# A change to a kernel

A Trainium2 kernel in raw Bass. Each change is traced through the code before it is run; then its result is given, and at the end why.

## The inputs

From the reference program:

~~~python
kernel_name = 'mk_gnn_ffn_d2_gnn_r16_cf9c41'
~~~

The reference program's inputs, by name, type and shape:

~~~text
x: float32 [625, 768]
src: int32 [10000]
dst: int32 [10000]
edge_type_34: int32 [10000]
L0_gnn_W1: float32 [768, 768]
L0_gnn_a_src1: float32 [8, 96]
L0_gnn_a_dst1: float32 [8, 96]
L0_gnn_b1: float32 [768]
L0_gnn_W2: float32 [768, 768]
L0_gnn_a_src2: float32 [1, 768]
L0_gnn_a_dst2: float32 [1, 768]
L0_gnn_b2: float32 [768]
L0_ffn_v_w: float32 [768]
L0_ffn_v_b: float32 []
L0_ffn_gate_w: float32 [768, 8]
L0_ffn_gate_b: float32 [8]
L0_ffn_w1: float32 [8, 768, 192]
L0_ffn_b1: float32 [8, 192]
L0_ffn_w2: float32 [8, 192, 768]
L0_ffn_b2: float32 [8, 768]
L0_ffn_out_w: float32 [2, 768]
L0_ffn_out_b: float32 [768]
L0_ffn_bk_scale: float32 [768]
L1_gnn_W_rel: float32 [34, 768, 768]
L1_gnn_W_root: float32 [768, 768]
L1_gnn_b_rgcn: float32 [768]
L1_gnn_W_gcn: float32 [768, 768]
L1_gnn_b_gcn: float32 [768]
L1_ffn_Wr: float32 [768, 8]
L1_ffn_w1: float32 [8, 768, 192]
L1_ffn_w3: float32 [8, 768, 192]
L1_ffn_w2: float32 [8, 192, 768]
L1_ffn_s1: float32 [768, 192]
L1_ffn_s3: float32 [768, 192]
L1_ffn_s2: float32 [192, 768]
~~~

## The kernel

This version passes the check below. Parts that the changes do not touch are left out, as marked.

~~~python
import concourse.bass as bass
from concourse import mybir
from contextlib import ExitStack, contextmanager
N, D = 625, 768
P = 125
T = N // P
K = D // 128
EDGES = 10000
EP = 125
ET = EDGES // EP
REL = 34
HEADS, HC = 8, D // 8
NE, F = 8, 192
FF = NE * F
FK = FF // 128
CAP = 196
# ... lines 17 to 20 left out
RT = 2
# ... lines 22 to 24 left out
FEW = 4
# ... lines 26 to 42 left out
MANY = -(-EDGES * MORE // ((RT + MORE - 1) * 128 + 1))
HALF = D // 2
BANK = 512
EPS = 1e-5
STAGES = [
    ("rows", [0, 0, 0, 1]), ("turn1", [0, 0, 3, 3]), ("relations_of", [1, 0, 0, 0]), ("ranks", [0, 1, 0, 0]),
    ("w1", [0, 0, 3, 2]), ("mask", [3, 2, 0, 0]), ("heads1", [HEADS - 1, HEADS, HEADS, HEADS]),
    ("last_sums", [0, 2, 0, 2]), ("turn_w2", [3, 3, 2, 2]), ("heads2", [3, 2, 1, 3]),
    ("turn3", [0, 3, 2, 0]), ("route1", [0, 0, 1, 3]), ("lists", [0, 0, 2, 0]), ("inner1", [6, 6, 0, 0]),
# ... lines 52 to 58 stand in the diff
RING = 3
# ... lines 60 to 65 stand in the diff
    return i * (2 * per) + (b * per + more)
TURN_W2 = [("turn", 0)] + [job for t in range(1, T) for job in (("turn", t), ("product", t - 1))] + [("product", T - 1)]
XT_TURNED = [0, K, K + T, K + 2 * T, K + 3 * T, 2 * K + 3 * T]
BEFORE, _n = {}, [0, 0, 0, 0]
for _name, _jobs in STAGES:
    BEFORE[_name] = list(_n)
# ... lines 72 to 75 left out
TW = P + P % 2
# ... lines 77 to 110 left out
    def sync(self):
        self.eng.wait_ge(self.own, self.n if self.extra is None else self.n + self.extra)
    def but(self, last):
        self.eng.wait_ge(self.own, self.n - last if self.extra is None else self.n - last + self.extra)
    def do(self, ins):
        self(ins)
        self.sync()
# ... lines 118 to 126 left out
def build(nc, x, src, dst, etype, w):
    f32, f32r, bf16 = mybir.dt.float32, mybir.dt.float32r, mybir.dt.bfloat16
    i32, u32, i16 = mybir.dt.int32, mybir.dt.uint32, mybir.dt.int16
    ALU, ACT, AX = mybir.AluOpType, mybir.ActivationFunctionType, mybir.AxisListType
    out = w["out"]
    z_dram = nc.dram_tensor("z_dram", [FIRST + MANY * 128, D], f32).ap()
# ... lines 133 to 139 stand in the diff
    mat_dram = nc.dram_tensor("mat_dram", [BC, 16], f32).ap()
    rho_dram = nc.dram_tensor("rho_dram", [BC, 4], f32).ap()
    green_dram = nc.dram_tensor("green_dram", [2, N], f32).ap()
    ctx = ExitStack()
    with ctx:
        def sb(name, shape, dt=f32, where=ctx):
            return where.enter_context(nc.sbuf_tensor(name, shape, dt))
        def sem(name):
            return ctx.enter_context(nc.semaphore(name))
        x_res = sb("x_res", [P, T, D])
        with ExitStack() as under:
            xn_all = sb("xn", [128, T, D], f32, under)
        xT_lo = sb("xT_lo", [128, T, K, 128], f32r)
# ... lines 153 to 160 left out
        xT_hi = sb("xT_hi", [128, T, K, TW], f32r)
# ... lines 162 to 165 left out
        ident = sb("ident", [128, 128])
# ... lines 167 to 173 left out
        comb1 = sb("comb1", [P, T, NE])
# ... lines 175 to 206 left out
        def slot(q):
            return PS[:, q * 2 * BANK:(q + 1) * 2 * BANK]
        full = [sem(f"slot{q}_full") for q in range(4)]
# ... lines 210 to 240 left out
        whole_ready, z_begun, z_filled = sem("whole_ready"), sem("z_begun"), sem("z_filled")
        ld_shared, ld_w13, ld_w2e = sem("ld_shared"), [sem(f"ld_w13_{b}") for b in range(RING)], [sem(f"ld_w2_{b}") for b in range(RING)]
        inlist2_ready, rows2_ready = sem("inlist2_ready"), sem("rows2_ready")
# ... lines 244 to 249 stand in the diff
        m_gathered, m_stored, m_split_lo = sem("m_gathered"), sem("m_stored"), sem("m_split_lo")
        m_loaded = [sem("m_loaded0"), sem("m_loaded1")]
        act_more, dve_more, pe_more = sem("act_more"), sem("dve_more"), sem("pe_more")
# ... lines 253 to 290 left out
                before = sb("before", [P, P], f32, edges)
# ... lines 292 to 303 left out
        with g:
# ... lines 305 to 312 left out
            S = sb("S", [BC, BC + 2, 8], f32, g)
# ... lines 314 to 329 left out
            w1_parts = [[sb(f"w1_{part}_{b}", [128, K, 128], f32r, g) for part in ("hi", "lo")] for b in range(SETS)]
            gate_parts = [sb(f"gate_{part}", [128, K, NE + 1], f32r, g) for part in ("hi", "lo")]
# ... lines 332 to 357 left out
        with late:
# ... lines 359 to 364 left out
            pre = sb("pre", [128, SHARED + OWN13 + 2 * OWN2], f32, late)
# ... lines 366 to 369 left out
            w13 = [pre[:, SHARED:SHARED + OWN13].rearrange("p (k f) -> p k f", k=K)]
            s2, w2e_0 = (pre[0:rows, SHARED + OWN13 + n * OWN2:SHARED + OWN13 + (n + 1) * OWN2].rearrange("p (c d) -> p c d", c=2)
                         for n, rows in enumerate((HC, 128)))
# ... lines 373 to 398 left out
            w13 += [wroot[:, :, :].rearrange("p k d -> p (k d)")[:, b * K * 2 * F:(b + 1) * K * 2 * F].rearrange("p (k f) -> p k f", k=K)
                    for b in range(2)]
            fx = [sb(f"fx{b}", [128, D], f32, g) for b in range(4)]
            fxT = [sb(f"fxT{b}", [128, K, CAP], f32, g) for b in range(2)]
            gate = [tail[:, b * 2 * CAP:(b + 1) * 2 * CAP].rearrange("p (c n) -> p c n", c=2) for b in range(2)]
            hidden = [sb(f"hidden{b}", [128, 2, CAP], f32, g) for b in range(2)]
# ... lines 405 to 408 left out
            inlist2 = [sb(f"inlist2_{b}", [P, T, RT * 128], bf16, g) for b in range(4)]
# ... lines 410 to 414 left out
            ysel = sb("ysel", [P, T, NE], f32, g)
            yrow = sb("yrow", [128, 2, T], u32, g)
            yw_all = sb("yw", [128, 2, T], f32, g)
# ... lines 418 to 426 stand in the diff
            low, high = ((0, REL - 1), (RT, RT + MORE - 1))[what]
            return eng.value_load(more_at[0:1, what, first:MANY][:, bass.ds(m, 1)], min_val=low, max_val=high)
        def number_of(eng, number, most):
# ... lines 430 to 441 left out
        psT = lambda q: slot(q)[:, 0:T * 128].rearrange("p (t c) -> p t c", c=128)
# ... lines 443 to 456 left out
        def _(sp):
# ... lines 458 to 460 left out
            sp.dma_start(x_res[:, :, :], x.rearrange("(t p) d -> p t d", p=P)).then_inc(ld_x, 16)
# ... lines 462 to 482 left out
            with sp.If(total > FEW):
                for n in range(FEW, MANY, FEW):
                    rows = min(FEW, MANY - n) * 128
                    sp.dma_start(z_dram[FIRST + n * 128:FIRST + n * 128 + rows, :], x[0:rows, :]).then_inc(z_begun, 16)
# ... lines 487 to 584 left out
            def load_w13(e, b, signal):
                for first, n, of in ((0, 0, slice(0, F)), (F, 1, slice(128, F)), (256, 1, slice(0, 128))):
                    sp.dma_start(w13[b][:, :, first:first + of.stop - of.start], v13[n][e, :, :, of]).then_inc(signal, 16)
# ... lines 588 to 601 left out
            for e in range(RING, NE):
                sp.wait_ge(inner_full, SH + 3 * (e - RING + 1))
                load_w13(e, e % RING, ld_w13[e % RING])
                sp.wait_ge(outer_full, SH + RT * (e - RING + 1))
                load_w2e(e, e % RING)
            for t in range(T):
                sp.wait_ge(tile_done, t + 1)
                for first, end in ((0, EVEN), (EVEN, P)):
                    sp.dma_start(out[t * P + first:t * P + end, :], x_res[first:end, t, :]).then_inc(out_stored, 16)
            sp.wait_ge(out_stored, 32 * T)
        @block.gpsimd
        def _(pool):
# ... lines 614 to 650 left out
            step(pool.tensor_tensor(ga, ga, in_group, ALU.subtract))
# ... lines 652 to 657 left out
            step(pool.tensor_tensor(rec[:, :, 2], dstf[:, :], gb[:, 0, :], ALU.subtract))
# ... lines 659 to 671 left out
            with step.turns(ET // AHEAD, 3) as j:
                step.do(pool.tensor_copy(idxb[:, :, :], cidx[:, :, bass.ds(j * AHEAD, AHEAD)]))
                pool.sem_inc(begun, 1)
                for n in range(AHEAD):
                    pool.indirect_dma_start(evwb[:, n:n + 1], None, inv_dram,
                                            bass.IndirectOffsetOnAxis(ap=idxb[:, 0, n:n + 1], axis=0)).then_inc(evw_loaded, 16)
                    pool.indirect_dma_start(zidxb[:, n:n + 1], None, zrow_dram,
# ... lines 679 to 687 left out
            def scatter_records(first, n):
# ... lines 689 to 691 left out
                for k in range(n):
                    pool.indirect_dma_start(edge_dram, bass.IndirectOffsetOnAxis(ap=idxb2[:, k:k + 1], axis=0), recb[:, k, :], None,
# ... lines 694 to 700 left out
            def gather_x(b, k, tiles=RT):
                pool.wait_ge(rows_ready, 2 * k + b + 1)
                pool.sem_inc(begun, 1)
                for j in range(tiles):
                    pool.indirect_dma_start(xg[b][j][:, :], None, xn_dram,
# ... lines 706 to 720 left out
            def further_gather(m):
                pool.wait_ge(dve_more, m * 11 + 8)
                pool.sem_inc(begun, 1)
                pool.indirect_dma_start(xg[0][0][:, :], None, xn_dram,
# ... lines 725 to 728 left out
            def gather_z(z_rows):
                pool.wait_ge(layer_done, 3)
                with pool.Fori(0, ET // 4) as j:
                    for b in range(4):
                        pool.wait_ge(idx_used, j * 4 + b + 1)
                        pool.sem_inc(begun, 1)
                        pool.indirect_dma_start(zg[b][0:EP, :], None, z_rows,
                                                bass.IndirectOffsetOnAxis(ap=zib[b][:, :], axis=0)).then_inc(gathered[b], 16)
            def gather_groups(z_rows):
                pool.wait_ge(layer_done, 3)
                for q in range(T * GT):
                    if q >= ZRING:
                        pool.wait_ge(msg_ready, q - ZRING + 1)
                    pool.indirect_dma_start(zrows[q % ZRING], None, z_rows,
                                            bass.IndirectOffsetOnAxis(ap=grow[:, q:q + 1], axis=0)).then_inc(gathered[q % ZRING], 16)
            for gather, rows in ((gather_z, "all"), (gather_groups, "fit")):
                with (pool.If(largest > GE) if rows == "all" else pool.Else()):
                    if rows == "fit":
# ... lines 747 to 757 left out
            for e in range(NE):
                pool.wait_ge(rows2_ready, e + 1)
                for j in range(RT):
                    k = e * RT + j
                    if k >= 4:
                        pool.wait_ge(turned, k - 3)
                    b = k % 4
                    pool.indirect_dma_start(fx[b][0:HT, :], None, xn_dram,
# ... lines 766 to 777 stand in the diff
        @block.scalar
        def _(act):
            step = Track(act, act_step)
            def evict(stage, q, k, dst_ap, src_ap, signal=None):
                act.wait_ge(full[q], BEFORE[stage][q] + k + 1)
                ins = act.activation(dst_ap, src_ap, ACT.Copy)
# ... lines 784 to 791 left out
            def sides(q):
                return slot(q).rearrange("p (b c) -> p b c", c=BANK)[0:P, :, 0:HALF]
            def unpack_high(n):
                act.wait_ge(onehots_used, ROUND[n + 1])
                step(act.activation(limb[n][:, :, :], packed(n)[:, :, REL:PK], ACT.Copy, bias=UNPACK_BIAS, scale=1.0 / PACK))
                step.do(act.activation(rel_high[n][:, :], packed_relations(n), ACT.Copy, bias=UNPACK_BIAS, scale=1.0 / PACK))
# ... lines 798 to 801 left out
            for k in range(K):
                q = 2 + k % 2
                evict("turn1", q, k // 2, xT[:, k, :].rearrange("p (t c) -> p t c", c=P), psT(q)[:, :, 0:P], xT_ready)
# ... lines 805 to 815 left out
            def exps1(b, h):
                if not isinstance(h, int) or h >= 2:
                    act.wait_ge(full[3], h + BEFORE["heads1"][3])
                for t in range(T):
                    for q, to, bias in ((1, e1[b], al[:, t, 0, bass.ds(h, 1)]), (2, e2[b], al_low[:, t, bass.ds(h, 1)])):
                        if t == 0:
                            act.wait_ge(full[q], h + BEFORE["heads1"][q] + 1)
                        ins = act.activation(to[:, t, :].rearrange("p (t c) -> p t c", c=P), psT(q)[0:P, :, 0:P],
# ... lines 824 to 830 left out
            def exps2(g):
# ... lines 832 to 834 left out
                for t in range(T):
                    for side, to, bias in ((0, e1[0], al[:, t, 0, 0:1]), (1, e2[0], al_low[:, t, 0:1])):
                        of = slot(q)[0:P, side * BANK:side * BANK + (i1 - i0) * 128].rearrange("p (i c) -> p i c", c=128)
                        step(act.activation(to[:, t, i0 * P:i1 * P].rearrange("p (i c) -> p i c", c=P), of[:, :, 0:P],
# ... lines 839 to 842 left out
            def head_scaled(b, h):
                act.wait_ge(sums_ready, h + 1)
                o = slot(3)[0:P, b * BANK:b * BANK + T * (HC + 1)].rearrange("p (t c) -> p t c", c=HC + 1)
                for t in range(T):
                    step(act.activation(xn[:, t, bass.ds(h * HC, HC)], o[:, t, 0:HC], ACT.Copy, scale=smax[:, 3 + b, t:t + 1]))
# ... lines 848 to 872 left out
            def w1_high(to, raw_part):
                step.do(act.activation(to, raw_part, ACT.Copy))
# ... lines 875 to 1003 left out
            def further_tile(m):
                mine = Track(act, act_more)
                mine.extra = m * 4
                for half in range(2):
                    act.wait_ge(m_loaded[half], m * 16 + 16)
                    mine.do(act.activation(whi[0][:, half * KH:(half + 1) * KH, :],
                                           raw[:, half * KH:(half + 1) * KH, :], ACT.Copy))
                act.wait_ge(pe_more, m * 3 + 2)
                mine.do(act.activation(xhi[0][0][:, :, :], columns_of(0), ACT.Copy))
                act.wait_ge(pe_more, m * 3 + 3)
                act.wait_ge(m_stored, m * 16 + 16)
                mine.do(act.activation(zb[0][0].rearrange("p (b c) -> p b c", b=2),
                                       slot(2).rearrange("p (b c) -> p b c", c=BANK)[:, :, 0:HALF], ACT.Copy))
# ... lines 1017 to 1024 left out
            def high(i, b, z):
                act.wait_ge(gathered[z], i * 16 + 16)
                act.wait_ge(hot_ready, i * 4 + z + 1)
                step.do(act.activation(mhi[b][0:EP, :], zg[z][0:EP, :], ACT.Copy, scale=gtmp[:, z:z + 1]))
                act.sem_inc(msg_hi, 1)
            def tile_high(n):
                q, k = MSG_SLOT[n]
                act.wait_ge(full[q], BEFORE["messages"][q] + k + 1)
                act.activation(h1_hi[:, n, :].rearrange("p (b c) -> p b c", b=2), sides(q), ACT.Copy, scale=dinv[:, n:n + 1]).then_inc(msg_hi, 1)
# ... lines 1034 to 1038 left out
            with act.Else():
                act.wait_ge(graph_ready, 1)
                for q in range(T * GT):
# ... lines 1042 to 1044 left out
                    act.activation(mhi[q % 4][:, :], zrows[q % ZRING], ACT.Copy, scale=grec[:, q, 1:2]).then_inc(msg_hi, 1)
                    if q in WHOLE_AT:
                        t = WHOLE_AT.index(q)
                        act.activation(cnt_whole[:, t, 0:HALF_N + HALF_MM], counts[:, t, 0:HALF_N + HALF_MM], ACT.Copy).then_inc(whole_ready, 1)
# ... lines 1049 to 1056 left out
            for k in range(0, K, 2):
                act.activation(gcn_hi[:, k:k + 2, :], wgcn[:, k:k + 2, :], ACT.Copy).then_inc(split_hi, 1)
            for k, (q, n) in enumerate(GCN_SUM):
                act.wait_ge(full[q], BEFORE["gcn_sum"][q] + n + 1)
                act.activation(in_halves(sum_hi, k), halves_of(q), ACT.Copy).then_inc(xT_ready, 1)
            for t, (q, n) in enumerate(TURN6):
                root(var_ready, STD_BEFORE[4] + t + 1, rstd[:, t:t + 1], t5[:, 0, t:t + 1])
                evict("turn6", q, n, xT[:, :, t * P:(t + 1) * P], columns2(q)[:, :, 0:P], xT_ready)
            def take_x(n, j):
                act.wait_ge(turned, n * RT + j + 1)
                step.do(act.activation(fxT[n % 2][:, :, j * HT:(j + 1) * HT], columns2(0)[:, :, 0:HT], ACT.Copy))
                act.sem_inc(x_taken, 1)
            def y_out(n, j):
                act.wait_ge(outer_full, SH + n * RT + j + 1)
                if n > 0:
                    act.wait_ge(y_stored[j], 16 * n)
                step.do(act.activation(yb[j][0:HT, :].rearrange("p (b c) -> p b c", b=2),
                                       slot(2)[0:HT, :].rearrange("p (b c) -> p b c", c=BANK)[:, :, 0:HALF], ACT.Copy))
# ... lines 1075 to 1080 stand in the diff
                act.sem_inc(srow_ready, 1)
            def expert_gates(n):
                act.wait_ge(inner_full, SH + 3 * n + 1)
                step.do(act.activation(gate[n % 2][0:F - 128, 1, :], slot(1)[0:F - 128, 0:CAP], ACT.Silu))
                act.sem_inc(gate_ready, 1)
                act.wait_ge(inner_full, SH + 3 * n + 2)
                step.do(act.activation(gate[n % 2][:, 0, :], slot(1)[:, BANK:BANK + CAP], ACT.Silu))
# ... lines 1088 to 1092 left out
            def shared_turned(t):
                act.wait_ge(h_turned, t + 1)
                if t >= 2:
                    act.wait_ge(outer_full, t - 1)
                step.do(act.activation(hhT[t % 2][:, :, 0:P], slot(3)[0:HC, BANK + 256:2 * BANK].rearrange("p (c n) -> p c n", c=2)[:, :, 0:P], ACT.Copy))
# ... lines 1098 to 1111 left out
            for j in range(RT):
                take_x(0, j)
            for n in range(NE):
                expert_gates(n)
                if n < 2:
                    if n == 1:
                        score_row(4)
                    for j in range(RT):
                        y_out(n, j)
                        take_x(n + 1, j)
                    score_row(3 if n == 0 else n + SPREAD_AHEAD)
# ... lines 1123 to 1133 stand in the diff
            step = Track(dve, dve_step)
            do = step.do
            def tt(o, a, b, op):
                return dve.tensor_tensor(o, a, b, op)
# ... lines 1138 to 1141 left out
            def norm_steps(n, source):
                for t in range(T):
                    for s in range(2):
                        step(dve.bn_stats(stats[:, t, s, :], source[:, t, s * HALF:(s + 1) * HALF]))
# ... lines 1146 to 1155 left out
                for t in range(T):
                    do(ts(xn[:, t, :], source[:, t, :], mv[:, t, 0:1], rstd[:, t:t + 1], ALU.subtract, ALU.mult))
                    dve.sem_inc(xn_ready, 1)
                    yield
            def norm_tile(n, source, t):
                for s in range(2):
                    step(dve.bn_stats(stats[:, t, s, :], source[:, t, s * HALF:(s + 1) * HALF]))
# ... lines 1163 to 1168 left out
                do(ts(xn[:, t, :], source[:, t, :], mv[:, t, 0:1], rstd[:, t:t + 1], ALU.subtract, ALU.mult))
# ... lines 1170 to 1229 left out
            first_norm = norm_steps(1, x_res)
            for j in range(ET):
# ... lines 1232 to 1237 left out
                if j == ET - 2 * K + AHEAD - 1:
                    dve.wait_ge(full[3], BEFORE["rows"][3] + 1)
# ... lines 1240 to 1320 left out
            def rows(q, b, n=RT):
# ... lines 1322 to 1356 left out
            def shift_steps(b, h):
# ... lines 1358 to 1365 left out
                dve.scalar_tensor_tensor(rcol[b][:, :, 1], target, 0.2, smax[:, 2, :], ALU.mult, ALU.subtract).then_inc(r_ready, 1)
# ... lines 1367 to 1431 left out
            of, tile_n = smore[:, :, :], iota16[0:1, 0:MANY]
# ... lines 1433 to 1726 left out
            for c in range(PARTED):
                dve.wait_ge(xhi_ready, c + 1)
                tt(h_low[:, c, PARTED_FROM * P:N], hT[:, c, PARTED_FROM * P:N], h_high[:, c, :].bitcast(f32),
                   ALU.subtract).then_inc(xlo_ready, 1)
                dve.wait_ge(split_hi, FK + 2 + c)
                dve.wait_ge(used, c + 1)
                tt(w2_low[:, c, :], fw2[:, c, :], w2_high[c].bitcast(f32), ALU.subtract).then_inc(split_lo, 1)
# ... lines 1734 to 1739 left out
            for t in range(T):
                q = t % 4
                dve.wait_ge(full[q], BEFORE["outer1"][q] + t // 4 + 1)
                xr = x_res[:, t, :].rearrange("p (b c) -> p b c", b=2)
# ... lines 1744 to 1874 left out
            with dve.Else():
                last_step, step.n = step.n, first_step
                def h1_out(n):
                    q, k = MSG_SLOT[n]
                    dve.wait_ge(msg_hi, T * GT + T if n == T - 1 else (n + 1) * GT + TILE_AT + 1 + n + 1)
                    do(dve.scalar_tensor_tensor(h1_lo[:, n, :].rearrange("p (b c) -> p b c", b=2),
                                                slot(q).rearrange("p (b c) -> p b c", c=BANK)[0:P, :, 0:HALF], dinv[:, n:n + 1],
                                                h1_hi[:, n, :].bitcast(f32).rearrange("p (b c) -> p b c", b=2), ALU.mult, ALU.subtract))
                    free_slot(q)
                    dve.sem_inc(h1_ready, 1)
                for q in range(T * GT):
# ... lines 1886 to 1889 left out
                    dve.scalar_tensor_tensor(mlo[q % 4][:, :], zrows[q % ZRING], grec[:, q, 1:2], mhi[q % 4][:, :].bitcast(f32),
                                             ALU.mult, ALU.subtract).then_inc(msg_ready, 1)
# ... lines 1892 to 1897 left out
            for k in range(0, K, 2):
                dve.wait_ge(split_hi, 2 * REL + SPLITS1 + k // 2 + 1)
                tt(gcn_lo[:, k:k + 2, :], wgcn[:, k:k + 2, :], gcn_hi[:, k:k + 2, :].bitcast(f32), ALU.subtract).then_inc(split_lo, 1)
            for k, (q, n) in enumerate(GCN_SUM):
                dve.wait_ge(xT_ready, XT_TURNED[4] + k + 1)
                do(tt(in_halves(sum_lo, k), halves_of(q), in_halves(sum_hi, k).bitcast(f32), ALU.subtract))
                free_slot(q)
                dve.sem_inc(xlo_ready, 1)
            for t, (q, n) in enumerate(GCN_W):
                dve.wait_ge(full[q], BEFORE["gcn_w"][q] + n + 1)
                xr = x_res[:, t, :].rearrange("p (b c) -> p b c", b=2)
                do(dve.scalar_tensor_tensor(xr, slot(q).rearrange("p (b c) -> p b c", c=BANK)[0:P, :, 0:HALF],
                                            dinv[:, t:t + 1], xr, ALU.mult, ALU.add))
                free_slot(q)
                do(tt(x_res[:, t, :], x_res[:, t, :], gbrow[:, :], ALU.add))
                if t == T - 1:
                    dve.sem_inc(layer_done, 1)
                norm_tile(4, x_res, t)
# ... lines 1916 to 1923 left out
            dve.wait_ge(full[3], BEFORE["slot3"][3] + 1)
            do(dve.tensor_copy(small[:, 2, LOGITS_WITH:T, :], slot(3)[0:P, 0:(T - LOGITS_WITH) * NE].rearrange("p (t e) -> p t e", e=NE)))
            route(2, None, False)
            score, lower, higher = small[:, 7, :, :], small[:, 4, :, :], small[:, 6, :, :]
            above, level, tied, place_row = (small[:, i, :, :] for i in (8, 9, 10, 11))
            do(dve.scalar_tensor_tensor(score, asg[:, :, :], -1.0, comb1[:, :, :], ALU.add, ALU.add))
# ... lines 1930 to 1933 left out
            def add_shared(t):
                dve.wait_ge(outer_full, t + 1)
                xr = x_res[:, t, :].rearrange("p (b c) -> p b c", b=2)
                do(tt(xr, slot(SHARED_SLOT[t]).rearrange("p (b c) -> p b c", c=BANK)[0:P, :, 0:HALF], xr, ALU.add))
                dve.sem_inc(outer_taken, 1)
            def rank(e, first, end):
                row = srow[e % 2]
                if first == 0:
                    dve.wait_ge(srow_ready, e + 1)
# ... lines 1943 to 1949 left out
            def placed(e):
# ... lines 1951 to 1953 left out
                do(dve.scalar_tensor_tensor(chosen, above[:, :, e], float(CAP), asg[:, :, e], ALU.is_lt, ALU.mult))
# ... lines 1955 to 1958 left out
                for t in range(T):
                    step(dve.tensor_scalar(inlist2[e % 4][:, t, 0:CAP], iota16[:, 0:CAP], poscol[:, t:t + 1], None, ALU.is_equal))
                step.sync()
                dve.sem_inc(inlist2_ready, 1)
            def rows2(e):
                dve.wait_ge(places_full, e + 1)
                L = slot(0)[0:HT, PLACES:PLACES + 2 * RT].rearrange("p (j c) -> p j c", c=2)
                do(dve.tensor_copy(node[0:HT, :], L[:, :, 0]))
                do(dve.scalar_tensor_tensor(xrow2[0:HT, e, :], L[:, :, 1], 128.0, node[0:HT, :], ALU.mult, ALU.add))
                dve.sem_inc(rows2_ready, 1)
            def hidden_rest(n):
                dve.wait_ge(gate_ready, SH + 2 * n + 1)
                do(tt(hidden[n % 2][0:F - 128, 1, :], gate[n % 2][0:F - 128, 1, :], slot(1)[F - 128:128, 0:CAP], ALU.mult))
            def hidden_first(n):
                dve.wait_ge(gate_ready, SH + 2 * n + 2)
# ... lines 1974 to 1984 stand in the diff
                for c, hot in enumerate((lower, higher)):
                    do(tt(ysel[:, :, :], yrow_f[:, :, :], hot, ALU.mult))
                    do(dve.tensor_reduce(yw[:, c, :], ysel[:, :, :], AX.X, ALU.add))
                do(dve.tensor_copy(yrow[:, :, :], yw_all[:, :, :]))
                dve.sem_inc(yrow_ready, 1)
                do(ts(above, above, float(CAP), None, ALU.is_lt))
                do(tt(comb1[:, :, :], comb1[:, :, :], above, ALU.mult))
                for c, hot in enumerate((lower, higher)):
                    do(tt(ysel[:, :, :], comb1[:, :, :], hot, ALU.mult))
                    do(dve.tensor_reduce(yw[:, c, :], ysel[:, :, :], AX.X, ALU.add))
# ... lines 1995 to 2022 left out
            rank(3, 3, T)
            placed(3)
            rank(4, 0, 3)
# ... lines 2026 to 2032 stand in the diff
                    rank(n + 3, 0, 3)
                if n + 2 < NE:
                    rows2(n + 2)
                if n + 3 < NE:
                    rank(n + 3, 3, T)
# ... lines 2038 to 2051 stand in the diff
                n = k + BEFORE[stage][q]
                if not isinstance(n, int) or n > 0:
                    pe.wait_ge(free[q], n)
            def piece(o, c0, n):
# ... lines 2056 to 2080 left out
            for j in range(ROUND[2], ET):
                count_chunk(j, 2)
                k = j - (ET - 2 * K)
                if k == 0:
                    pe.wait_ge(region_free, 2)
                    pe.wait_ge(groups_ready, 1)
                    take("rows", 3, 0)
# ... lines 2088 to 2090 left out
                if k >= 0 and k % 2 == 0:
                    k //= 2
                    take("turn1", 2 + k % 2, k // 2)
                    for t in range(T):
                        mm = pe.transpose(psT(2 + k % 2)[:, t, 0:P], xn[:, t, k * 128:(k + 1) * 128], ident[0:P, 0:P])
                    mm.then_inc(full[2 + k % 2], 1)
            def spread(q, column):
                for t in range(T):
                    mm = pe.transpose(psT(q)[0:P, t, 0:P], column(t).broadcast_to([P, P]), ident[0:P, 0:P])
                mm.then_inc(full[q], 1)
            def relations_of_targets():
# ... lines 2102 to 2104 left out
                for t in range(T):
                    mm = pe.transpose(slot(0)[0:P, t * REL:(t + 1) * REL], relc[:, t * P:(t + 1) * P], ident[0:REL, 0:REL])
# ... lines 2107 to 2120 left out
            for t, (q, n) in enumerate(W1_SLOT):
                take("w1", q, n)
                for k in range(K):
                    for side in range(2):
                        mm = pe.matmul(slot(q)[0:P, side * BANK:side * BANK + HALF], xT[:, k, t * P:(t + 1) * P],
                                       gw[0][:, k, side * HALF:(side + 1) * HALF], start=(k == 0), stop=(k == K - 1))
# ... lines 2127 to 2131 left out
                for i in MASKS_WITH.get(t, ()):
                    q, n = MASK_SLOT[i]
                    take("mask", q, n)
                    for m in range(T):
                        mm = pe.transpose(psT(q)[0:P, m, 0:P], cnt[:, m, i * P:(i + 1) * P], ident[0:P, 0:P])
# ... lines 2137 to 2161 left out
            for t in range(T):
                pe.wait_ge(cols_ready, t + 1)
                for h, q in ((0, 3), (1, 0)):
                    mm = pe.transpose(psT(q)[0:P, t, 0:P], al[:, t, 0, h:h + 1].broadcast_to([P, P]), ident[0:P, 0:P])
# ... lines 2166 to 2285 left out
            pe.transpose(slot(2)[:, 0:FK], b1r, ident[0:FK, 0:FK]).then_inc(full[2], 1)
# ... lines 2287 to 2481 left out
            with pe.Else():
                pe.wait_ge(ld_root, 48)
                for n in range(T):
                    for q in range(n * GT, (n + 1) * GT):
                        pe.wait_ge(msg_ready, q + 1)
                        for high, part in ((True, mhi[q % 4]), (False, mlo[q % 4])):
                            for s in range(2):
                                mm = pe.matmul(slot(MSG_SLOT[n][0])[0:P, s * BANK:s * BANK + HALF], hotf[q % 4][:, 0:P],
                                               part[:, s * HALF:(s + 1) * HALF],
# ... lines 2491 to 2501 left out
                for k in range(3):
                    take_sum(k)
                    for t in range(T - 1):
                        for rows in (h1_hi, h1_lo):
                            neighbours(k, t, rows, cnt_whole, rows is h1_hi and t == 0, False)
# ... lines 2507 to 2512 left out
                for k in range(3, K):
                    take_sum(k)
                    for t in range(T):
                        for rows in (h1_hi, h1_lo):
                            mm = neighbours(k, t, rows, cnt_whole, rows is h1_hi and t == 0, rows is h1_lo and t == T - 1)
                    mm.then_inc(full[GCN_SUM[k][0]], 1)
            def gcn_weight(t):
                q, n = GCN_W[t]
                take("gcn_w", q, n)
                for k in range(K):
# ... lines 2523 to 2525 left out
                    for n, (sums, weight) in enumerate(((sum_hi, gcn_hi), (sum_hi, gcn_lo), (sum_lo, gcn_hi))):
                        for side in range(2):
                            mm = pe.matmul(slot(q)[0:P, side * BANK:side * BANK + HALF], sums[:, k, t * P:(t + 1) * P],
                                           weight[:, k, side * HALF:(side + 1) * HALF], start=(k == 0 and n == 0), stop=(k == K - 1 and n == 2))
                mm.then_inc(full[q], 1)
            def shared_inner(t):
                pe.wait_ge(xT_ready, XT_TURNED[5] + t + 1)
                pe.wait_ge(free[t // 2], BEFORE["slot3"][t // 2])
# ... lines 2534 to 2538 left out
            def last_logits():
                pe.wait_ge(free[3], BEFORE["slot3"][3])
# ... lines 2541 to 2549 left out
            for t in range(1, T):
                gcn_weight(t)
                turn_tile("turn6", 5, t - 1, *TURN6[t - 1])
            pe.wait_ge(ld_shared, 64)
            shared_inner(0)
            turn_tile("turn6", 5, T - 1, *TURN6[T - 1])
# ... lines 2556 to 2558 left out
            def shared_turn(t):
# ... lines 2560 to 2562 left out
                for c in range(2):
                    o = BANK + 256 + c * 128
                    mm = pe.transpose(slot(3)[0:HC, o:o + P], shh[:, t, c * HC:(c + 1) * HC], ident[0:P, 0:P])
                mm.then_inc(h_turned, 1)
            def shared_outer(t, q):
                pe.wait_ge(hT_ready, t + 1)
                pe.wait_ge(h2_ready, min(2 * q + 2, T))
                if t >= 3:
                    pe.wait_ge(outer_taken, t - 1)
                for c in range(2):
                    for s in range(2):
                        mm = pe.matmul(slot(q)[0:P, s * BANK:s * BANK + HALF], hhT[t % 2][:, c, 0:P], s2[:, c, s * HALF:(s + 1) * HALF],
                                       start=(c == 0), stop=(c == 1))
                mm.then_inc(outer_full, 1)
            def score_spread(e):
                pe.wait_ge(scol_ready, e + 1)
                pe.wait_ge(srow_ready, e)
                spread(3, lambda t: scol[e % 2][:, t:t + 1])
            def list_places(e):
                pe.wait_ge(inlist2_ready, e + 1)
                for j in range(RT):
                    c = PLACES + 2 * j
                    for t in range(T):
# ... lines 2586 to 2591 stand in the diff
                if k:
                    pe.wait_ge(x_taken, k)
                for c in range(K):
                    mm = pe.transpose(slot(0)[:, c * 128:c * 128 + HT], fx[k % 4][0:HT, c * 128:(c + 1) * 128], ident[0:HT, 0:HT])
                mm.then_inc(turned, 1)
            def inner_product(e, between=lambda: None):
                weights = w13[e % RING]
                pe.wait_ge(ld_w13[e % RING], 48 * (e // RING + 1))
                pe.wait_ge(x_taken, RT * (e + 1))
                pe.wait_ge(h2_ready, SH + e)
                pe.wait_ge(outer_taken, SH - 1)
                for part, n, q, bank in INNER:
                    if part == "up":
                        between()
                        pe.wait_ge(outer_taken, SH + RT * e)
                    for k in range(K):
# ... lines 2608 to 2620 stand in the diff
            shared_inner(3)
            shared_turn(1)
            shared_inner(4)
            pe.wait_ge(hT_ready, 2)
# ... lines 2625 to 2627 left out
            pe.wait_ge(srow_ready, 1)
# ... lines 2629 to 2635 left out
            pe.wait_ge(outer_taken, 1)
            list_places(0)
            pe.wait_ge(srow_ready, 2)
# ... lines 2639 to 2648 left out
            for j in range(RT):
                outer_product(0, j)
# ... lines 2651 to 2653 left out
            for j in range(RT):
                outer_product(1, j)
# ... lines 2656 to 2659 left out
            for e in range(2, NE):
# ... lines 2661 to 2663 left out
                outer_product(e, 0)
                if e + 1 < NE:
                    turn_x(e + 1, 1)
                if e + SPREAD_AHEAD < NE:
                    score_spread(e + SPREAD_AHEAD)
# ... lines 2669 to 2675 stand in the diff
    "L0_gnn_a_dst1",
    "L0_gnn_b1",
    "L0_gnn_W2",
    "L0_gnn_a_src2",
# ... lines 2680 to 2705 left out
def kernel(**inputs):
# ... lines 2707 to 2711 left out
    for name in ["x", "src", "dst", "edge_type_34"] + _WEIGHTS:
# ... lines 2713 to 2716 left out
        aps[name] = nc.dram_tensor(f"in_{name}", a.shape, mybir.dt.from_np(a.dtype), kind="ExternalInput").ap()
    aps["out"] = nc.dram_tensor("out_0", (N, D), mybir.dt.float32, kind="ExternalOutput").ap()
# ... lines 2719 to 2721 left out
~~~

## The check

Each version is built for the chip and then run in the instruction-level simulator with its race detector on. The run must end, and the outputs must be finite and agree with the reference within bounds. A version can fail by a data race, a semaphore race, a deadlock, NaN or inf, wrong values, a read of memory that it has not written, or a refusal by the build. The simulator fills memory that was never written with NaN and refuses most reads of bytes that still belong to an earlier tile.

## Change 1, to the kernel above

~~~diff
--- before.py
+++ after.py
@@ -52,7 +52,7 @@
     ("outer1", [2, 1, 1, 1]),
     ("turn4", [0, 2, 2, 1]), ("relations", [REL + EXTRA, REL, REL + EXTRA, REL]),
     ("messages", [1, 2, 1, 1]), ("gcn_sum", [1, 2, 2, 1]), ("gcn_w", [0, 0, 2, 3]),
-    ("turn6", [2, 2, 1, 0]), ("slot3", [0, 0, 0, 1 + NE]),
+    ("turn6", [2, 2, 1, 0]), ("slot3", [0, 0, 0, 1 + NE + RT]),
 ]
 SH = T
 HT = CAP // 2
@@ -60,6 +60,8 @@
 SPREAD_AHEAD = 4
 LOGITS_WITH = 3
 PLACES = 768
+FINAL = NE - 1
+JOINED_SLOT = (1, 3, 2, 0, 1)
 assert CAP % 2 == 0 and 2 * CAP <= BANK
 INNER = (("both", 1, 1, 0), ("gate", 0, 1, 1), ("up", 2, 2, 0))
 def at(i, b, per, more=0):
@@ -133,7 +135,7 @@
     inv_dram = nc.dram_tensor("inv_dram", [REL * N, 1], f32).ap()
     zrow_dram = nc.dram_tensor("zrow_dram", [REL * N, 1], u32).ap()
     xn_dram = nc.dram_tensor("xn_dram", [T * 128, D], f32).ap()
-    y_dram = nc.dram_tensor("y_dram", [NE * CAP, D], f32).ap()
+    y_dram = nc.dram_tensor("y_dram", [FINAL * CAP, D], f32).ap()
     edge_dram = nc.dram_tensor("edge_dram", [T * GE, 4], f32).ap()
     v_dram = nc.dram_tensor("v_dram", [N], f32).ap()
     comb_dram = nc.dram_tensor("comb_dram", [NE, N], f32).ap()
@@ -244,6 +246,7 @@
         turned, x_taken, inner_full, gate_ready, h2_ready = sem("turned"), sem("x_taken"), sem("inner_full"), sem("gate_ready"), sem("h2_ready")
         h_turned, hT_ready, outer_full, outer_taken = sem("h_turned"), sem("hT_ready"), sem("outer_full"), sem("outer_taken")
         places_full = sem("places_full")
+        hots_ready, y_hi, y_lo, joined = sem("hots_ready"), sem("y_hi"), sem("y_lo"), sem("joined")
         y_stored, scol_ready, srow_ready, yrow_ready = [sem("y_stored0"), sem("y_stored1")], sem("scol_ready"), sem("srow_ready"), sem("yrow_ready")
         tile_done = sem("tile_done")
         y_lower_gathered, y_gathered = sem("y_lower_gathered"), [sem(f"y_gathered{t}") for t in range(1, T)]
@@ -418,9 +421,13 @@
             yw = yw_all[0:P, :, :]
             picked = sb("picked", [P, 2, T], f32, g)
             xrow2 = sb("xrow2", [128, NE, RT], u32, g)
+            ident16 = sb("ident16", [P, P], bf16, g)
+            y_split = [[xT_lo[:, :, :, :].rearrange("p t k c -> p (t k c)")[:, (part * RT + j) * D:(part * RT + j + 1) * D] for j in range(RT)]
+                       for part in range(2)]
+            hots = [xT_hi[:, :, :, :].rearrange("p t k c -> p (t k) c")[:, j * T:(j + 1) * T, 0:P] for j in range(RT)]
             y_parts = lambda b: [b[:, :, :].rearrange("p k f -> p (k f)")[:, i * D:(i + 1) * D] for i in range(3)]
-            y_lower = y_parts(w13[0]) + [fx[1][:, :], fx[2][:, :]]
-            y_higher = y_parts(w13[1]) + [fx[3][:, :], sb("yg9", [128, D], f32, g)[:, :]]
+            y_lower = y_parts(w13[(FINAL - 2) % RING]) + [fx[0][:, :], fx[1][:, :]]
+            y_higher = y_parts(w13[(FINAL - 1) % RING]) + [fx[3][:, :], sb("yg9", [128, D], f32, g)[:, :]]
         def relation_at(eng, n):
             return eng.value_load(order_at[0:1, :][:, bass.ds(n, 1)], min_val=0, max_val=REL - 1)
         def extra_of(eng, m, what, first=0):
@@ -766,12 +773,12 @@
                                             bass.IndirectOffsetOnAxis(ap=xrow2[0:HT, e, j:j + 1], axis=0)).then_inc(x_gathered[b // 2][b % 2], 16)
             pool.wait_ge(yrow_ready, 1)
             for b in range(2):
-                pool.wait_ge(y_stored[b], 16 * (NE - 1))
+                pool.wait_ge(y_stored[b], 16 * (FINAL - 1))
             for t in range(T):
-                pool.indirect_dma_start(y_lower[t], None, y_dram[0:(NE - 1) * CAP, :],
+                pool.indirect_dma_start(y_lower[t], None, y_dram[0:(FINAL - 1) * CAP, :],
                                         bass.IndirectOffsetOnAxis(ap=yrow[:, 0, t:t + 1], axis=0)).then_inc(y_lower_gathered, 16)
             for b in range(2):
-                pool.wait_ge(y_stored[b], 16 * NE)
+                pool.wait_ge(y_stored[b], 16 * FINAL)
             for t in range(T):
                 pool.indirect_dma_start(y_higher[t], None, y_dram,
                                         bass.IndirectOffsetOnAxis(ap=yrow[:, 1, t:t + 1], axis=0)).then_inc(y_gathered[max(t - 1, 0)], 16)
@@ -1075,6 +1082,13 @@
                 act.sem_inc(outer_taken, 1)
                 row = n * CAP + j * HT
                 act.dma_start(y_dram[row:row + HT, :], yb[j][0:HT, :]).then_inc(y_stored[j], 16)
+            def y_last(j):
+                act.wait_ge(outer_full, SH + FINAL * RT + j + 1)
+                of = slot(0 if j else 2)[0:HT, :].rearrange("p (b c) -> p b c", c=BANK)[:, :, 0:HALF]
+                act.activation(y_split[0][j][0:HT, :].rearrange("p (b c) -> p b c", b=2), of, ACT.Copy).then_inc(y_hi, 1)
+            def hot_out(j):
+                act.wait_ge(full[3], BEFORE["slot3"][3] + 1 + NE + j + 1)
+                act.activation(hots[j][0:HT, :, :], psT(3)[0:HT, :, 0:P], ACT.Copy).then_inc(hots_ready, 1)
             def score_row(k):
                 act.wait_ge(full[3], BEFORE["slot3"][3] + 1 + k + 1)
                 step.do(act.activation(srow[k % 2][:, :, :], psT(3)[0:P, :, 0:P], ACT.Copy))
@@ -1123,11 +1137,16 @@
                     continue
                 if n + 1 < NE:
                     take_x(n + 1, 0)
+                if n == FINAL:
+                    for j in range(RT):
+                        y_last(j)
+                    continue
                 y_out(n, 0)
-                if n + 1 < NE:
-                    take_x(n + 1, 1)
+                take_x(n + 1, 1)
                 if n + SPREAD_AHEAD < NE:
                     score_row(n + SPREAD_AHEAD)
+                elif n >= FINAL - RT:
+                    hot_out(n - (FINAL - RT))
                 y_out(n, 1)
         @block.vector
         def _(dve):
@@ -1974,11 +1993,19 @@
                 dve.wait_ge(inner_full, SH + 3 * n + 3)
                 do(tt(hidden[n % 2][:, 0, :], gate[n % 2][:, 0, :], slot(2)[:, 0:CAP], ALU.mult))
                 dve.sem_inc(h2_ready, 1)
+            def add_lower():
+                dve.wait_ge(y_lower_gathered, 16 * T)
+                for t in range(T):
+                    step(dve.scalar_tensor_tensor(x_res[:, t, :], y_lower[t][0:P, :], yw[:, 0, t:t + 1], x_res[:, t, :], ALU.mult, ALU.add))
+                step.sync()
             def row_tables():
                 do(tt(ysel[:, :, :], asg[:, :, :], rev[:, :].unsqueeze(1).broadcast_to([P, T, NE]), ALU.mult))
                 do(dve.tensor_reduce(yw[:, 0, :], ysel[:, :, :], AX.X, ALU.max))
                 do(tt(lower, ysel[:, :, :], yw[:, 0, :].unsqueeze(2).broadcast_to([P, T, NE]), ALU.is_equal))
                 do(tt(higher, asg[:, :, :], lower, ALU.subtract))
+                do(tt(higher[:, :, FINAL - 1], higher[:, :, FINAL - 1], lower[:, :, FINAL - 1], ALU.add))
+                step(dve.memset(higher[:, :, FINAL], 0.0))
+                do(dve.memset(lower[:, :, FINAL - 1], 0.0))
                 do(ts(ysel[:, :, :], rev[:, :].unsqueeze(1).broadcast_to([P, T, NE]), float(-CAP), float(NE * CAP), ALU.mult, ALU.add))
                 do(dve.scalar_tensor_tensor(yrow_f[:, :, :], above, float(CAP - 1), ysel[:, :, :], ALU.min, ALU.add))
                 do(dve.memset(yw_all[:, :, :], 0.0))
@@ -2026,7 +2053,10 @@
             rows2(3)
             rank(4, 3, T)
             placed(4)
+            do(dve.tensor_copy(ident16[:, :], ident[0:P, 0:P]))
             for n in range(2, NE):
+                if n == FINAL:
+                    add_lower()
                 hidden_rest(n)
                 hidden_first(n)
                 if n + 3 < NE:
@@ -2038,14 +2068,26 @@
                     placed(n + 3)
                 elif n + 3 == NE:
                     row_tables()
-            dve.wait_ge(y_lower_gathered, 16 * T)
+            def add_higher(t):
+                dve.wait_ge(y_gathered[max(t - 1, 0)], 32 if t < 2 else 16)
+                do(dve.scalar_tensor_tensor(x_res[:, t, :], y_higher[t][0:P, :], yw[:, 1, t:t + 1], x_res[:, t, :], ALU.mult, ALU.add))
+            def last_low(j):
+                dve.wait_ge(y_hi, j + 1)
+                of = slot(0 if j else 2)[0:HT, :].rearrange("p (b c) -> p b c", c=BANK)[:, :, 0:HALF]
+                lanes = lambda a: a[0:HT, :].rearrange("p (b c) -> p b c", b=2)
+                tt(lanes(y_split[1][j]), of, lanes(y_split[0][j]).bitcast(f32), ALU.subtract).then_inc(y_lo, 1)
+            add_higher(0)
+            add_higher(1)
+            last_low(0)
+            add_higher(2)
+            last_low(1)
+            add_higher(3)
+            add_higher(4)
             for t in range(T):
-                step(dve.scalar_tensor_tensor(x_res[:, t, :], y_lower[t][0:P, :], yw[:, 0, t:t + 1], x_res[:, t, :], ALU.mult, ALU.add))
-            step.sync()
-            for t in range(T):
-                dve.wait_ge(y_gathered[max(t - 1, 0)], 32 if t < 2 else 16)
-                dve.scalar_tensor_tensor(x_res[:, t, :], y_higher[t][0:P, :], yw[:, 1, t:t + 1], x_res[:, t, :],
-                                         ALU.mult, ALU.add).then_inc(tile_done, 1)
+                dve.wait_ge(joined, t + 1)
+                xr = x_res[:, t, :].rearrange("p (b c) -> p b c", b=2)
+                dve.scalar_tensor_tensor(xr, slot(JOINED_SLOT[t]).rearrange("p (b c) -> p b c", c=BANK)[0:P, :, 0:HALF],
+                                         comb1[:, t, FINAL:NE], xr, ALU.mult, ALU.add).then_inc(tile_done, 1)
         @block.tensor
         def _(pe):
             def take(stage, q, k):
@@ -2586,6 +2628,15 @@
                         mm = pe.matmul(slot(0)[0:HT, c:c + 2], inlist2[e % 4][:, t, j * HT:(j + 1) * HT], node_of[:, t, :],
                                        start=(t == 0), stop=(t == T - 1))
                 mm.then_inc(places_full, 1)
+            def turn_hots(j):
+                pe.wait_ge(inlist2_ready, NE)
+                if j == 0:
+                    pe.wait_ge(srow_ready, NE)
+                else:
+                    pe.wait_ge(hots_ready, j)
+                for t in range(T):
+                    mm = pe.matmul(psT(3)[0:HT, t, 0:P], inlist2[FINAL % 4][:, t, j * HT:(j + 1) * HT], ident16[:, :], start=True, stop=True)
+                mm.then_inc(full[3], 1)
             def turn_x(e, j):
                 k = e * RT + j
                 pe.wait_ge(x_gathered[k % 4 // 2][k % 2], 16 * (REL // 2 + (k % 2 == 0) + k // 4 + 1))
@@ -2608,13 +2659,14 @@
                         mm = pe.matmul(slot(q)[:, bank * BANK:bank * BANK + CAP], weights[:, k, n * 128:(n + 1) * 128], fxT[e % 2][:, k, :],
                                        start=(k == 0), stop=(k == K - 1))
                     mm.then_inc(inner_full, 1)
-            def outer_product(e, j):
+            def outer_product(e, j, q=2):
                 pe.wait_ge(h2_ready, SH + e + 1)
-                pe.wait_ge(outer_taken, SH + RT * e + j)
+                if q == 2:
+                    pe.wait_ge(outer_taken, SH + RT * e + j)
                 pe.wait_ge(ld_w2e[e % RING], 32 * (e // RING + 1))
                 for c, rows in enumerate((128, F - 128)):
                     for s in range(2):
-                        mm = pe.matmul(slot(2)[0:HT, s * BANK:s * BANK + HALF], hidden[e % 2][0:rows, c, j * HT:(j + 1) * HT],
+                        mm = pe.matmul(slot(q)[0:HT, s * BANK:s * BANK + HALF], hidden[e % 2][0:rows, c, j * HT:(j + 1) * HT],
                                        w2e[e % RING][0:rows, c, s * HALF:(s + 1) * HALF], start=(c == 0), stop=(c == 1))
                 mm.then_inc(outer_full, 1)
             shared_turn(0)
@@ -2669,7 +2721,27 @@
                 if e + 2 < NE:
                     pe.wait_ge(x_taken, RT * (e + 2))
                     list_places(e + 2)
-                outer_product(e, 1)
+                if FINAL - RT <= e < FINAL:
+                    turn_hots(e - (FINAL - RT))
+                outer_product(e, 1, 0 if e == FINAL else 2)
+            def join(t, j):
+                q = JOINED_SLOT[t]
+                for part in range(2):
+                    for side in range(2):
+                        mm = pe.matmul(slot(q)[0:P, side * BANK:side * BANK + HALF], hots[j][0:HT, t, :],
+                                       y_split[part][j][0:HT, side * HALF:(side + 1) * HALF], start=(j == 0 and part == 0), stop=(j == RT - 1 and part == 1))
+                if j == RT - 1:
+                    mm.then_inc(joined, 1)
+            pe.wait_ge(hots_ready, RT)
+            for j in range(RT):
+                pe.wait_ge(y_lo, j + 1)
+                for t in range(3):
+                    join(t, j)
+            for t in range(3, T):
+                if t == 4:
+                    pe.wait_ge(tile_done, 1)
+                for j in range(RT):
+                    join(t, j)
 _WEIGHTS = [
     "L0_gnn_W1",
     "L0_gnn_a_src1",
~~~

### Trace

1. Hunks in diff order.
 - `STAGES`: "slot3" entry for slot 3 grows by RT. New `FINAL = 7` and `JOINED_SLOT = (1, 3, 2, 0, 1)`.
 - `y_dram` shrinks from 8·196 to 7·196 rows.
 - New semaphores `hots_ready, y_hi, y_lo, joined`.
 - SBUF: new `ident16`; `y_split` views in `xT_lo`, `hots` views in `xT_hi`; `y_lower`/`y_higher` move to `w13[2]`/`w13[0]`, with `fx[0]`, `fx[1]` for the lower list.
 - Pool: lower gather after 6 stores per half, higher after 7.
 - ACT: `y_last`, `hot_out`; the loop for n≥2 is rearranged.
 - DVE: `add_lower` moves before expert 7, `row_tables` edits the masks, new `ident16` copy, tail of `add_higher`, `last_low` and the joined sum.
 - PE: `turn_hots`, `outer_product(..., q)` with slot 0 for the final half, `join`.

2. Routing masks. `ysel = asg*rev`, and the row base `rev*(-CAP) + NE*CAP` must be e·196, so rev = 8−e. The maximum picks the lowest assigned expert as `lower`; `higher` is the other.
 The edit adds lower[6] into higher[6], then clears higher[7] and lower[6]. Pair (2,5) is unchanged. Pair (3,7): higher becomes empty. Pair (6,7): higher is expert 6, lower is empty. Pair (2,6): higher stays 6. Lower 7 is impossible with two assigned experts.
 So lower is in 0..5 and higher in 1..6. Rows are bounded by 6·196+195 = 1371 < 1372, and lower by 5·196+195 = 1175 < 1176. An empty mask gives row 0 and weight 0, and row 0 holds expert 0's stored output. In bounds.
 The add and the last memset go through `do`, which waits; the memset between them touches a different column.

3. Stores and gathers. `y_out` runs for n=0..6 only, giving 16·7 = 112 on each `y_stored`; the waits are 96 and 112. Does anything still want expert 7's store or `outer_taken`? The largest such PE waits are `SH + RT*e` = SH+14 for expert 7 in `inner_product` and `outer_product(7, 0)`; y_out(6,1) supplies SH+14. The second half skips the wait by `if q == 2`. Closed.

4. Are the gather targets free? Expert e uses `w13[e % 3]`: 5→2, 6→0, 7→1. The lower gather into w13[2] follows y5's stores, after inner_product(5). The higher one into w13[0] follows y6's stores. Expert 7's w13[1] is left alone.
 `fx`: expert 6 uses indices 12,13 → 0,1; expert 7 uses 14,15 → 2,3. The lower gather uses fx[0], fx[1]: ACT does take_x(6,0) before y_out(5,0) and take_x(6,1) before y_out(5,1), and each take_x waits `turned`, so PE has read both. fx[3] is rewritten after y6's stores; y_out(6,1) follows take_x(7,1). fx[2] is untouched. Ordered.

5. `turn_hots`. It runs at e=5 and 6. It waits `inlist2_ready` 8: DVE does placed(7) at n=4. That needs score row 7, which ACT makes at n=3 from score_spread(7) at e=3. No cycle.
 inlist2[7 % 4] = inlist2[3] holds expert 7's list. `ident16` is written on DVE with `do` before the loop, so before that increment. Both operands are bf16; [125,98] stationary by [125,125] moving gives [98,125], the transpose. Each t takes 125 columns of a 128-column part of slot 3, t=4 in the second bank; none crosses a bank. Each t is a complete start/stop product, so a later start in the bank clears bits and leaves earlier data alone, as the Trainium skill's PSUM page says.

6. Slot 3 reuse. j=0 waits `srow_ready` 8, so score_row(7) has read it. j=1 waits `hots_ready` 1. full[3] counts one for logits, 8 spreads, then the two hot turns: hot_out(0) waits base+1+8+1, hot_out(1) one more. Matched.

7. Order of ACT and PE, e=5. PE: outer(5,0), turn_x(6,1), list_places(7) after `x_taken` 14, turn_hots(0), outer(5,1). ACT: take_x(6,0), y_out(5,0), take_x(6,1) giving 14, hot_out(0), y_out(5,1). They mesh.
 e=6: turn_x(7,1), turn_hots(1) after hots_ready 1, outer(6,1); ACT does take_x(7,1), hot_out(1), y_out(6,1). They mesh too. At n=7 only y_last runs, waiting SH+15 and SH+16.

8. Does `add_lower` before expert 7's hidden stage block itself? It waits 80. The gathers need yrow_ready (row_tables, n=5) and y5's stores. These need hidden(5), before it on DVE, and no later DVE work. Pool issues expert 7's fx gathers first; those need rows2(7), done at DVE n=5. No cycle.

9. Slot 0 for outer(7,1). Earlier users are list_places(7), read by rows2(7) before expert 7's gather, and turn_x(7,*), read by take_x before `x_taken` 16, which inner_product(7) waits for. Free. Slot 2 for outer(7,0) keeps its old wait, and its "up" reader ends with h2_ready SH+8.

10. Hi/lo split. ACT writes y_split[0][j] from PSUM, increments y_hi; DVE waits j+1, subtracts one PSUM and one SBUF input (one PSUM input is allowed) and increments y_lo. The four parts take 4·768 = 3072 of 5·6·128 = 3840 elements of xT_lo. hots takes 10 of 30 rows of 126 in xT_hi. Both are f32r tensors.
 Could they overwrite live data? xT_lo probably lies over `xn`, whose space is released first; xn's users (turn6, the xn_dram store) precede the expert gathers. The shared expert's xT reads precede the expert loop on PE. What `tail`, home of `gate`, lies over is left out; nothing printed places it there.

11. `join` banks. t=0 slot 1: readers were gates and hidden of expert 7, finished before h2_ready SH+8, which precedes outer(7,0) on PE. t=1 slot 3: hots_ready 2. t=2 slot 2: y_lo 1, after both ACT and DVE read it. t=3 slot 0: y_lo 2. t=4 slot 1 again: `tile_done` 1, after DVE has read tile 0.
 Each side has its own bank, started only at j=0, part 0, so interleaving over t in different slots clears nobody's bits. While j=0 joins run, last_low(1) reads slot 0, which is not written until t=3. No collision.

12. Does `joined` with `tile_done` cycle? PE raises joined 1,2,3 for t=0,1,2 at j=1, then t=3, then waits tile_done 1. DVE needs only joined 1 for it, and y_lo 2 precedes that on DVE. The last wait joined 5 follows. Progress holds.

13. Values. The join gives, for each node, its row of expert 7, or zero if not in the list; `comb1[:, t, FINAL:NE]` is [P,1] and already masked in row_tables. hi plus lo restores the fp32 row and the hots are exact 0/1. x_res received lower in add_lower, higher through `do`, then this; the store waits tile_done. Each contribution counts once.

14. The added SBUF is 250 bytes per partition; the total cannot be formed. No fault is found. The riskiest access is join t=4 back into slot 1, closed by `pe.wait_ge(tile_done, 1)`; next is the reuse of xT_lo/xT_hi, where some layout lines are left out. Forecast: the version passes.

Verdict before the run: it passes the check (chance of passing: 84 in 100).

### Result

The version passed the check. It also gave the right result on a Trainium2 chip.

## Why change 1 passed

A near version failed with a data race:

~~~text
RaceCondition: Single-core race (core 0)
WRITE(pre) without proper synchronization with prior op READ(pre) which is PE instruction #6645, but this WRITE is only synchronized with PE instructions through #6644. The current op is SDMA packets on SWDGE queue 0 (qPoolDynamic) engines 0,1,2,3,4,5,6,7,8,9,10,11,12,13,14,15 (#412 on engine 0).
Prior Instruction I-12365 :  PE Matmult wait:S[outer_taken]>=4 out=[dt.float32@PS_set+1024:[[4096, 128], [1, 196]]] in=[dt.float32@fxT0_set:[[1176, 128], [1, 196]], dt.float32@pre_set+2480:[[7728, 128], [1, 128]]] start_tensor_calc=True stop_tensor_calc=False tile_size=(128, 128) tile_position=(0, 0) 
[cut]
~~~

From that version to this one:

~~~diff
--- before.py
+++ after.py
@@ -427,5 +427,5 @@
             hots = [xT_hi[:, :, :, :].rearrange("p t k c -> p (t k) c")[:, j * T:(j + 1) * T, 0:P] for j in range(RT)]
             y_parts = lambda b: [b[:, :, :].rearrange("p k f -> p (k f)")[:, i * D:(i + 1) * D] for i in range(3)]
-            y_lower = y_parts(w13[0]) + [fx[1][:, :], fx[2][:, :]]
+            y_lower = y_parts(w13[(FINAL - 2) % RING]) + [fx[0][:, :], fx[1][:, :]]
             y_higher = y_parts(w13[(FINAL - 1) % RING]) + [fx[3][:, :], sb("yg9", [128, D], f32, g)[:, :]]
         def relation_at(eng, n):
~~~

The tightest place is the reuse of expert weight buffers as gather targets. The Pool queue starts the lower gather once `pool.wait_ge(y_stored[b], 16 * (FINAL - 1))` passes. That is 96, so six stores per half, through expert 5. It orders the gather behind expert 5's products and none of expert 6's.

`inner_product(e)` reads `w13[e % RING]`, so expert 6 reads `w13[0]`, a view of `pre`. The near version put the lower rows in `y_parts(w13[0])`. Its message names a SWDGE write of `pre` against PE #6645, synchronized only through #6644. That matmul reads `fxT0_set` and `pre_set` and waits `outer_taken` >= 4, as `SH - 1` gives: likely the first matmul of expert 6's inner product.

Here `y_parts(w13[(FINAL - 2) % RING])` is `w13[2]`, last read by expert 5. The higher gather takes `w13[0]` only after 112, when expert 6 is stored.

The same line replaces `fx[1]`, `fx[2]` by `fx[0]`, `fx[1]`. Expert 7's gathers 14 and 15 land in `fx[2]`, `fx[3]`, so the old list likely had a second overlap (the message does not report it). The rule, that a wait orders only what its increments follow, comes from the code and the message.

The trace in hindsight. Step 4 decided it: expert 5→2, 6→0, 7→1, with `fx` indices 12, 13 → 0, 1 and 14, 15 → 2, 3. Both gather targets are free behind 96 and 112; the near version broke the one behind 96. One sentence of step 7 is false: at n=7 ACT does not run only `y_last`, since the loop calls `expert_gates(n)` first for every n. Nothing in the forecast turns on it. Step 10 rested on a guess, "xT_lo probably lies over `xn`", and on left-out users of the `xT_lo` and `xT_hi` bytes. Step 14 could not form the space total. The pass settles both for the simulator and the build, and the chip run gave right results.

To carry over. When a gather reuses ring buffers before the ring has finished, compute each buffer's last reader by index and check that the count waited for covers that reader, not merely the previous stage.
